# A change to a kernel

A Trainium2 kernel in raw Bass. Each change is traced through the code before it is run; then its result is given, and at the end why.

## The inputs

From the reference program:

~~~python
kernel_name = 'mk_vit_tower_d2_tok_img768_r4_1c9512'
~~~

The reference program's inputs, by name, type and shape:

~~~text
x: float32 [16, 3, 96, 96]
L0_tok_W_proj: float32 [192, 768]
L0_tok_b_proj: float32 [192]
L0_attn_gamma: float32 [192]
L0_attn_beta: float32 [192]
L0_attn_w_qkv: float32 [192, 2304]
L0_attn_w_out: float32 [768, 192]
L0_attn_b_out: float32 [192]
L0_ffn_w_in: float32 [1024, 192]
L0_ffn_g_in: float32 [192]
L0_ffn_w_out: float32 [192, 512]
L0_ffn_g_out: float32 [512]
L1_attn_qkv_weight: float32 [576, 192]
L1_attn_q_bias: float32 [192]
L1_attn_v_bias: float32 [192]
L1_attn_proj_weight: float32 [192, 192]
L1_attn_proj_bias: float32 [192]
L1_attn_ttt_lr_weight: float32 [12, 1, 192]
L1_attn_ttt_lr_bias: float32 [12, 1]
L1_attn_ttt_norm_weight: float32 [12, 16]
L1_attn_ttt_norm_bias: float32 [12, 16]
L1_attn_W1: float32 [12, 16, 16]
L1_attn_b1: float32 [12, 1, 16]
L1_ffn_gate_w: float32 [8, 192]
L1_ffn_w13: float32 [8, 1024, 192]
L1_ffn_w2: float32 [8, 192, 512]
L1_ffn_norm_w: float32 [8, 192]
~~~

## The kernel

This version passes the check below. Parts that the changes do not touch are left out, as marked.

~~~python
import math
from contextlib import ExitStack
import numpy as np
import concourse.bass as bass
from concourse import mybir
F32, BF16, F16, U32 = mybir.dt.float32, mybir.dt.bfloat16, mybir.dt.float16, mybir.dt.uint32
ALU, ACT, AX = mybir.AluOpType, mybir.ActivationFunctionType, mybir.AxisListType
B, NP, D = 16, 36, 192
T = B * NP
CPP = 768
KC = CPP // 128
NT = -(-T // 128)
HF = D // 2
AH, AD = 12, 64
HP = AH // 2
PAIRS = B // 2
FH = 512
TH, TD = 12, 16
G3 = 3
TT = -(-B // G3)
TR = G3 * NP
E, CAP = 8, int(math.ceil(1.25 * 2 * T / 8))
SH = CAP // 2
PARTS = ((0, 0), (0, 1), (1, 0))
MAGIC = 12582912.0
ROWS = {}
_at = 0
for _name, _n in [("vb", D), ("b_proj", D), ("lrb", TH), ("b_out", D), ("g_in", D), ("g_out", FH), ("pb", D),
                  ("tg", D), ("tb", D), ("b1", D)]:
    ROWS[_name] = (_at, _n)
    _at += _n
NROW = _at
def rows_of(i):
    return min(128, T - 128 * i)
def tower(nc, d, out):
    ctx = ExitStack()
    with ctx:
# ... lines 38 to 42 left out
        v_scr = nc.dram_tensor("v_scratch", (T, AH * 2 * AD), F16).ap()
        V_W, K_W, WQKV_W = B * HP * 128, HP * B * 72, 2 * 3 * AH * AD
        arenaV = sb("arena_v", [128, V_W])
        arenaK = sb("arena_k", [128, K_W + WQKV_W])
        Vbd = arenaV[0:72, :].bitcast(F16).rearrange("p (b h y c x) -> p b h y c x", b=B, h=HP, y=2, x=2)
        Kbd = arenaK[:, 0:K_W].bitcast(F16).rearrange("p (x h b c) -> p x h b c", x=2, h=HP, b=B)
        wqkv = arenaK[0:HF, K_W:].bitcast(F16).rearrange("p (x j n) -> p x j n", x=2, j=2)
# ... lines 50 to 61 left out
        arena = sb("arena_2", [128, A2W])
# ... lines 63 to 79 left out
        aoT = xpT
        x16 = carve([0], 2, 2, T, rows=HF, dt=F16)
        v_sb = carve(at, NT, AH, AD, 2, dt=F16)
        qT = carve(at, 2, HP, T + 64 - NP, dt=F16)
        woT = carve(at, 2, HP, D, dt=F16)
        P = carve(at, 3, 432)
        P16 = carve(at, 2, 2, 432, dt=F16)
        PT = carve(at, 2, 2, 768, rows=72, dt=F16)
# ... lines 88 to 160 left out
        tri, ones16 = sb("tri", [128, 128], F16), sb("ones16", [128, 128], F16)
        iota = sb("iota", [128, CAP], F16)
        iota8 = sb("iota8", [128, E])
        slot = sb("slot", [SH, 2])
        bmask = sb("bmask", [TR, G3])
        hsel = sb("hsel", [HF, 2, TH], F16)
# ... lines 167 to 173 stand in the diff
        wkn = sb("wkn", [HF, 2, D])
        w1s = sb("w1s", [HF, 2, TD])
        bdw1 = sb("bdw1", [HF + 1, 2, HF])
        wpj = sb("wpj", [HF, 2, D])
        gateT = sb("gateT", [HF, 2, E])
        st, mv = sb("st", [128, NT, 6]), sb("mv", [128, NT, 2])
        arg, rs, half_ = sb("arg", [128, 2 * NT]), sb("rs", [128, 2 * NT]), sb("mhalf", [128, 2 * NT])
        mx, sm, ri = sb("mx", [128, 2, AH]), sb("sm", [128, 2, AH]), sb("ri", [128, 2, AH])
        am, c1, qs = sb("am", [128, NT]), sb("c1", [128, NT]), sb("qs", [128, NT])
        am2, c2, ssq = sb("am2", [128, NT]), sb("c2", [128, NT]), sb("ssq", [128, NT])
        wsum, mw, sw, mwd = sb("wsum", [128, 2]), sb("mw", [128, 2]), sb("sw", [128, 2]), sb("mwd", [128, 2])
# ... lines 185 to 189 left out
        wmean = sb("wmean", [HF, 2])
# ... lines 191 to 193 left out
        ones, nmagic = sb("ones", [128, 1]), sb("nmagic", [128, 1])
# ... lines 195 to 204 left out
        zeroed, idb_made = sem("zeroed"), sem("identity_bf16")
        v_stored, vbd_loaded = sem("v_stored"), [sem(f"v_of_pair{p}_loaded") for p in range(PAIRS)]
        exped, rinved, normed, hbias = sem("exped"), sem("rinved"), sem("normed"), sem("hbias")
        x_round, q_ready, yg_done, sq_done, arg2, pow2, y_round, yi_done = (sem(n) for n in (
            "xi_rounded", "xi_quantised", "y_times_g", "ysq_done", "y_arg", "y_pow", "y_rounded", "yi_quantised"))
        wq_part, wq_sum, wq_done = sem("weight_sums"), sem("weights_rounded"), sem("weights_quantised")
# ... lines 211 to 214 left out
        x_hi, x_lo, wv_hi, wv_lo, wqk_hi, wqk_lo, wo_hi, wo_lo = (sem(n) for n in (
            "patch_hi", "patch_lo", "wv_hi", "wv_lo", "wqk_hi", "wqk_lo", "wo_hi", "wo_lo"))
        xn_hi, xn_lo, q_hi, k_hi, v_hi, p_hi, p_lo, ao_hi = (sem(n) for n in (
# ... lines 218 to 232 left out
        def plan(*key, at=None):
            if at is None:
                at = ring[1][ring[0] % len(ring[1])]
                ring[0] += 1
            use[key] = (at, count[at])
            count[at] += 1
        for i in range(NT):
            plan("embed", i)
        for i in range(NT):
            plan("xnT", i)
# ... lines 243 to 265 stand in the diff
            ("gate", i) for i in range(2, NT)]
        for key, i in FFN_ORDER:
            plan(key, i)
            if key == "gate":
                plan("up", i)
        plan("wz")
        for i in range(NT):
            plan("yiT", i)
            plan("down", i)
        for i in range(NT):
            plan("x1T", i)
        for n in range(2):
            for key in ("B", "A"):
                for t in range(3 * n, 3 * n + 3):
                    plan(key, t)
        for j in range(2):
            for n in range(2):
                plan("Q", j, n)
# ... lines 284 to 315 left out
        def claim(eng, *key):
            b, n = use[key]
            if n:
                eng.wait_ge(free[b], n)
            return bank[b]
        def wait_full(eng, *key):
            b, n = use[key]
            eng.wait_ge(full[b], n + 1)
            return bank[b]
        def wait_evac(eng, *key):
            b, n = use[key]
            eng.wait_ge(free[b], n + 1)
        def fills(ins, *key):
            ins.then_inc(full[use[key][0]], 1)
        def frees(ins, *key):
            ins.then_inc(free[use[key][0]], 1)
# ... lines 332 to 340 left out
            def then(self, ins):
                self.do(ins)
                self.settle()
        def expert_high(pool, e):
            if e == 0:
                wait_full(pool, "PV", PAIRS - 1)
# ... lines 347 to 350 left out
        def negate_high(act, e):
            act.wait_ge(ehi_loaded[e], 32)
            nc.scalar.activation(w13p[e][:, 1], w13p[e][:, 0], ACT.Copy, scale=-1.0).then_inc(negated, 1)
            nc.scalar.activation(w2p[e][:, 1], w2p[e][:, 0], ACT.Copy, scale=-1.0).then_inc(negated, 1)
# ... lines 355 to 360 left out
        def _(sp):
            def load(dst, name, src=None):
                sp.dma_start(dst, d[name] if src is None else src).then_inc(loaded(name), 16)
            for k in range(KC):
                sp.dma_start(xraw[:, k, :], d["xT"][:, k, :]).then_inc(loaded(f"x{k}"), 16)
                sp.dma_start(wpraw[:, k, :], d["wpT"][:, k, :]).then_inc(loaded(f"x{k}"), 16)
# ... lines 367 to 370 left out
            for name, o in (("wv", 2 * AH * AD), ("wk", AH * AD), ("wq", 0)):
                load(wqkvraw[:, :, o:o + AH * AD], name, d["wqkv"][:, :, o:o + AH * AD])
            load(stage13, "w_in")
            load(stage2[:], "w_out2")
# ... lines 375 to 380 left out
            for i in range(NT):
                r = rows_of(i)
                wait_evac(sp, "v", i, 0)
                wait_evac(sp, "v", i, 1)
                sp.dma_start(v_scr[128 * i:128 * i + r, :], v_sb[0:r, i].rearrange("p h c x -> p (h c x)")).then_inc(v_stored, 16)
            sp.wait_ge(v_stored, 16 * NT)
            sp.wait_ge(zeroed, 2)
            src = v_scr.rearrange("(b k) (h y n) -> y k b h n", k=NP, h=HP, y=2)
            for b in range(B):
# ... lines 390 to 396 stand in the diff
                sp.wait_ge(fin, i + 1)
                sp.dma_start(out[128 * i:128 * i + r, :], h[0:r, i, :]).then_inc(stored, 16)
            sp.wait_ge(stored, 16 * NT)
        @block.tensor
        def _(pe):
            mm, tr = nc.tensor.matmul, nc.tensor.transpose
            for i in range(NT):
                claim(pe, "embed", i)
            for k in range(KC):
                pe.wait_ge(x_lo, 2 * k + 2)
                for i in range(NT):
                    r = rows_of(i)
                    for n, (a_, w_) in enumerate(PARTS):
                        ins = mm(at_bank("embed", i)[0:r, 0:D], xpT[:, a_, k, 128 * i:128 * i + r], wp16[:, w_, k, :],
                                 start=k == 0 and n == 0, stop=k == KC - 1 and n == 2)
                    if k == KC - 1:
                        fills(ins, "embed", i)
            pe.wait_ge(loaded("idh"), 16)
            def x_transposed(key, ln, tiles=range(NT)):
                pe.wait_ge(loaded("idf"), 16)
                for i in tiles:
                    r = rows_of(i)
                    bk = claim(pe, key, i)
# ... lines 420 to 422 left out
                    fills(ins, key, i)
            x_transposed("xnT", 0)
            pe.wait_ge(wv_lo, 1)
            for i in range(NT):
                r = rows_of(i)
                pe.wait_ge(xn_lo, i + 1)
                for c in range(2):
                    bk = claim(pe, "v", i, c)
                    for n, (a_, w_) in enumerate(PARTS):
                        for j in range(2):
# ... lines 433 to 459 stand in the diff
                wait_evac(pe, "PV", min(PAIRS - 1, (128 * (i + 1) - 1) // 72))
                bk = claim(pe, "wo", i)
                for hp in range(HP):
                    for n, (a_, w_) in enumerate(PARTS):
# ... lines 464 to 480 stand in the diff
                        pe.wait_ge(ready, p + 1)
# ... lines 482 to 500 stand in the diff
            pe.wait_ge(idb_made, 1)
            def xi_transposed(i):
                r = rows_of(i)
                bk = claim(pe, "xiT", i)
                pe.wait_ge(q_ready, i + 1)
# ... lines 506 to 508 left out
                fills(ins, "xiT", i)
            def gate_up(i):
                r = rows_of(i)
                pe.wait_ge(wq_done, 2)
                wait_evac(pe, "xiT", i)
                for key, o in (("gate", FH), ("up", 0)):
                    bk = claim(pe, key, i)
                    for j in range(2):
                        ins = mm(bk[0:r, :], xiT[:, j, 128 * i:128 * i + r], wiq[:, j, o:o + FH], start=j == 0, stop=j == 1)
                    fills(ins, key, i)
# ... lines 519 to 543 left out
            pe.wait_ge(zeroed, 3)
# ... lines 545 to 732 left out
        def _(dve):
# ... lines 734 to 749 left out
            for k in range(KC):
                dve.wait_ge(x_hi, 2 * k + 2)
                v.tensor_tensor(xpT[:, 1, k, :], xraw[:, k, :], xpT[:, 0, k, :], ALU.subtract).then_inc(x_lo, 1)
                v.tensor_tensor(wp16[:, 1, k, :], wpraw[:, k, :], wp16[:, 0, k, :], ALU.subtract).then_inc(x_lo, 1)
# ... lines 754 to 764 left out
            v.tensor_tensor(wqkv[:, 1, :, 1536:], wqkvraw[:, :, 1536:], wqkv[:, 0, :, 1536:], ALU.subtract).then_inc(wv_lo, 1)
            for i in range(NT):
                r = rows_of(i)
                dve.wait_ge(xn_hi, i + 1)
                v.tensor_tensor(x16[:, 1, :, 128 * i:128 * i + r], xnT[:, :, 128 * i:128 * i + r],
                                x16[:, 0, :, 128 * i:128 * i + r], ALU.subtract).then_inc(xn_lo, 1)
            dve.wait_ge(loaded("w_in"), 16)
            dve.wait_ge(loaded("w_out2"), 16)
            v.tensor_reduce(wsum[0:HF, 0:1], stage13[:, :, :], AX.XY, ALU.add, apply_absolute_value=True).then_inc(wq_part, 1)
            v.tensor_reduce(wsum[:, 1:2], stage2[:, :, :], AX.XY, ALU.add, apply_absolute_value=True).then_inc(wq_part, 1)
            for i in range(NT):
                r = rows_of(i)
                for c in range(2):
                    bk = wait_full(dve, "v", i, c)
                    dve.wait_ge(v_hi, 2 * i + c + 1)
                    frees(v.tensor_tensor(v_sb[0:r, i, 6 * c:6 * c + 6, :, 1], bk[0:r, 0:384].rearrange("p (h c) -> p h c", h=6),
                                          v_sb[0:r, i, 6 * c:6 * c + 6, :, 0], ALU.subtract), "v", i, c)
            dve.wait_ge(loaded("idf"), 16)
            v.tensor_copy(idb[:], idf[:]).then_inc(idb_made, 1)
            bk = wait_full(dve, "wmean")
            st_.do(v.tensor_scalar(mw[:, 0:1], bk[:, 0:1], 1.0 / (2 * FH * D), 1e-5, ALU.mult, ALU.max))
            frees(v.tensor_scalar(mw[:, 1:2], bk[:, 1:2], 1.0 / (FH * D), 1e-5, ALU.mult, ALU.max), "wmean")
            st_.settle()
# ... lines 788 to 818 stand in the diff
                st_.then(v.tensor_reduce(wmean[:, :], w1s[:, :, :], AX.X, ALU.add))
                st_.then(v.tensor_scalar(wmean[:, :], wmean[:, :], 1.0 / TD, None, ALU.mult))
                st_.then(v.tensor_tensor(w1s[:, :, :], w1s[:, :, :], wmean[:, :].unsqueeze(2).broadcast_to([HF, 2, TD]), ALU.subtract))
                for j in range(2):
                    ins = v.tensor_tensor(bdw1[0:HF, j, :].rearrange("p (a b) -> p a b", b=TD),
                                          w1s[:, j, :].unsqueeze(1).broadcast_to([HF, HF // TD, TD]),
# ... lines 825 to 828 left out
                st_.do(v.tensor_tensor(wb[:, :, 0:D], wa[:, :, D:2 * D], wb[:, :, D:2 * D], ALU.subtract))
                st_.do(v.tensor_tensor(gam2[:], row("tg", TR), row("tg", TR), ALU.mult))
                st_.do(v.tensor_tensor(qbt[:], cols[:, 6:8], cols[:, 8:10], ALU.add))
                st_.do(v.tensor_tensor(rowb[:, 0:D], row("tb", TR), row("vb", TR), ALU.subtract))
                st_.do(v.tensor_reduce(b1m[:], row("b1", TR).rearrange("p (a b) -> p a b", b=TD), AX.X, ALU.add))
# ... lines 834 to 839 left out
                st_.then(v.tensor_tensor(b1c[:].rearrange("p (a b) -> p a b", b=TD), row("b1", TR).rearrange("p (a b) -> p a b", b=TD),
                                         b1m[:].unsqueeze(2).broadcast_to([TR, TH, TD]), ALU.subtract))
                st_.do(v.tensor_copy(rowb[:, D:2 * D], b1c[:]))
                v.tensor_copy(bdw1[HF:HF + 1, :, :].rearrange("p j n -> p (j n)"), b1c[HF:HF + 1, :]).then_inc(bdw1_done, 1)
            def residual(i):
                r = rows_of(i)
                bk = wait_full(dve, "wo", i)
                frees(v.tensor_tensor(h[0:r, i, :], bk[0:r, 0:D], h[0:r, i, :], ALU.add), "wo", i)
# ... lines 848 to 860 stand in the diff
                    st_.then(v.tensor_reduce(mx[:, s % 2, :], sv, AX.X, ALU.max))
                    if s >= 3:
# ... lines 863 to 892 stand in the diff
                st_.do(normalise(NT + i + 1, i, last=False))
            residual(4)
            for g0, g1 in ((0, 3), (3, NT)):
                c = slice(g0, g1)
                if g0:
# ... lines 898 to 904 left out
                for i in range(g0, g1):
                    r = rows_of(i)
                    st_.do(v.tensor_reduce(am[0:r, i:i + 1], xc[0:r, i, :], AX.X, ALU.max, apply_absolute_value=True))
                st_.settle()
                st_.then(v.tensor_scalar(am[:, c], am[:, c], 1e-5, None, ALU.max))
                st_.do(v.tensor_scalar(c1[:, c], am[:, c], mwd[:, 0:1], None, ALU.mult))
                st_.then(v.reciprocal(qs[:, c], am[:, c]))
                st_.then(v.tensor_scalar(qs[:, c], qs[:, c], 127.0, None, ALU.mult))
                for i in range(g0, g1):
                    r = rows_of(i)
                    v.tensor_scalar(xc[0:r, i, :], xc[0:r, i, :], qs[0:r, i:i + 1], MAGIC, ALU.mult, ALU.add).then_inc(x_round, 1)
            for s in range(NT + 4):
# ... lines 917 to 925 left out
                if 0 <= s - 2 < NT:
# ... lines 927 to 934 left out
                    v.tensor_scalar(sg[0:r, i % 4, :], sg[0:r, i % 4, :], qs[0:r, i:i + 1], MAGIC, ALU.mult, ALU.add).then_inc(y_round, 1)
# ... lines 936 to 944 left out
                if s == 7:
                    dve.wait_ge(tw_hi, 4)
                    v.tensor_tensor(wb16[:, 1], wb[:, :, :], wb16[:, 0], ALU.subtract).then_inc(tw_lo, 1)
# ... lines 948 to 1013 left out
            def rstd_spread(n):
# ... lines 1015 to 1019 left out
                v.tensor_tensor(e_[:, :, 1, :].rearrange("p t (h c) -> p t h c", c=TD), rb,
                                e_[:, :, 0, :].rearrange("p t (h c) -> p t h c", c=TD), ALU.subtract).then_inc(e_done, 1)
            for n in range(2):
# ... lines 1023 to 1047 left out
                v.tensor_tensor(G16[:, 3 * n:3 * n + 3, 1, :], GG[:, 3 * n:3 * n + 3, :], G16[:, 3 * n:3 * n + 3, 0, :],
                                ALU.subtract).then_inc(tt_glo, 1)
            for t in range(TT + 3):
# ... lines 1051 to 1057 left out
                if 0 <= u < TT:
# ... lines 1059 to 1063 left out
                    v.tensor_tensor(sq16[:, u % 2, 1, :], sqf[:, u % 2, :], sq16[:, u % 2, 0, :], ALU.subtract).then_inc(sq_lo, 1)
# ... lines 1065 to 1104 left out
            for i in range(NT):
                r = rows_of(i)
                v.tensor_scalar(xs[0:r, i, :], h[0:r, i, :], mv[0:r, i, 0:1], rs[0:r, NT + i:NT + i + 1],
                                ALU.subtract, ALU.mult).then_inc(xs_f, 1)
            bk = wait_full(dve, "logits")
            dve.wait_ge(zeroed, 6)
# ... lines 1111 to 1119 left out
            v.tensor_tensor(wts[:, :, 0], top[:, :, 1], top[:, :, 0], ALU.subtract).then_inc(lam, 1)
# ... lines 1121 to 1145 left out
            v.tensor_tensor(cwp[:, :, :, 1], cw[:], cwp[:, :, :, 0], ALU.subtract).then_inc(cw_done, 1)
# ... lines 1147 to 1177 left out
            def z_split(e):
# ... lines 1179 to 1182 left out
                v.tensor_tensor(zp[:, 1], zf[:, :, :], zp[:, 0], ALU.subtract).then_inc(z_done, 1)
                st_.then(v.tensor_tensor(cws[:, e % 2, :], cwx[:, e % 2, :, 0], cwx[:, e % 2, :, 1], ALU.add))
            onehots(0)
            for s in range(E + 1):
# ... lines 1187 to 1193 left out
                if s >= 1:
# ... lines 1195 to 1205 left out
                    v.tensor_tensor(yp[:, 1], yf[:, :, :], yp[:, 0], ALU.subtract).then_inc(yp_done, 1)
                if s < E:
# ... lines 1208 to 1220 left out
                    v.tensor_tensor(actp[:, 1], actf[:, :, :], actp[:, 0], ALU.subtract).then_inc(act_done, 1)
# ... lines 1222 to 1227 left out
        def _(act):
# ... lines 1229 to 1233 left out
            for k in range(KC):
                act.wait_ge(loaded(f"x{k}"), 32)
                a(xpT[:, 0, k, :], xraw[:, k, :], ACT.Copy).then_inc(x_hi, 1)
                a(wp16[:, 0, k, :], wpraw[:, k, :], ACT.Copy).then_inc(x_hi, 1)
            act.wait_ge(loaded("cols"), 16)
            act.wait_ge(loaded("wv"), 16)
            a(wqkv[:, 0, :, 1536:], wqkvraw[:, :, 1536:], ACT.Copy).then_inc(wv_hi, 1)
            act.wait_ge(loaded("wk"), 16)
            a(wqkv[:, 0, :, 768:1536], wqkvraw[:, :, 768:1536], ACT.Copy).then_inc(wqk_hi, 1)
            for i in range(NT):
                r = rows_of(i)
                bk = wait_full(act, "xnT", i)
                for j in range(2):
                    ins = a(xnT[:, j, 128 * i:128 * i + r], bk[0:HF, 128 * j:128 * j + r], ACT.Identity,
                            scale=cols[:, j:j + 1], bias=cols[:, 2 + j:3 + j])
                frees(ins, "xnT", i)
                wait_evac(act, "xnT", i)
                a(x16[:, 0, :, 128 * i:128 * i + r], xnT[:, :, 128 * i:128 * i + r], ACT.Copy).then_inc(xn_hi, 1)
            act.wait_ge(loaded("wq"), 16)
            a(wqkv[:, 0, :, 0:768], wqkvraw[:, :, 0:768], ACT.Copy).then_inc(wqk_hi, 1)
            for i in range(NT):
                r = rows_of(i)
                for c in range(2):
# ... lines 1257 to 1303 stand in the diff
                act.wait_ge(loaded(name), 16)
            a(wa16[:, 0], wa[:, :, :], ACT.Copy).then_inc(tw_hi, 1)
            a(wpj16[:, 0], wpj[:, :, :], ACT.Copy).then_inc(tw_hi, 1)
            def xi_quantised(tiles):
                for i in tiles:
                    r = rows_of(i)
                    act.wait_ge(x_round, i + 1)
                    a(xi[0:r, i, :], xc[0:r, i, :], ACT.Identity, bias=nmagic[0:r, 0:1]).then_inc(q_ready, 1)
                for i in tiles:
                    r = rows_of(i)
                    bk = wait_full(act, "xiT", i)
                    frees(a(xiT[:, :, 128 * i:128 * i + r],
                            bk[0:HF, :].bitcast(BF16)[:, 0:256].rearrange("p (j n) -> p j n", j=2)[:, :, 0:r], ACT.Copy), "xiT", i)
            xi_quantised(range(3))
            for s in range(NT + 3):
# ... lines 1319 to 1337 left out
                if 0 <= s - 2 < NT:
# ... lines 1339 to 1342 left out
                    a(yi[0:r, i % 2, :], sg[0:r, i % 4, :], ACT.Identity, bias=nmagic[0:r, 0:1]).then_inc(yi_done, 1)
                if s == 0:
                    act.wait_ge(bdw1_done, 2)
                    a(base16[:, 0], bdw1[:, :, :], ACT.Copy).then_inc(tw_hi, 1)
                if s == 6:
                    wait_evac(act, "wz")
                    act.wait_ge(loaded("lrT"), 16)
                    a(wb16[:, 0], wb[:, :, :], ACT.Copy).then_inc(tw_hi, 1)
            for i in range(NT):
                r = rows_of(i)
                bk = wait_full(act, "x1T", i)
                a(xnp[:, 0, :, 128 * i:128 * i + r], bk[0:HF, 0:256].rearrange("p (j n) -> p j n", j=2)[:, :, 0:r],
                  ACT.Copy).then_inc(x1_hi, 1)
            def k_high(t):
# ... lines 1357 to 1359 left out
                a(K16[:, t % 3, 0, :], bk[0:TR, 0:D], ACT.Copy).then_inc(k1_hi, 1)
# ... lines 1361 to 1373 left out
            def gradient_high(n):
                act.wait_ge(tt_g, n + 1)
                a(G16[:, 3 * n:3 * n + 3, 0, :], GG[:, 3 * n:3 * n + 3, :], ACT.Copy).then_inc(tt_ghi, 1)
# ... lines 1377 to 1388 left out
            act.wait_ge(zeroed, 5)
            for j in range(2):
                for n in range(2):
                    bk = wait_full(act, "Q", j, n)
                    a(q16[0:HF, 0, j, 288 * n:288 * n + 288], bk[0:HF, 0:288], ACT.Identity, bias=cols[:, 8 + j:9 + j])
                    a(qtb[:, j, 288 * n:288 * n + 288], bk[0:HF, 0:288], ACT.Identity, bias=qbt[:, j:j + 1]).then_inc(q1_hi, 1)
# ... lines 1395 to 1398 left out
            def w_high(t):
# ... lines 1400 to 1403 left out
                a(W16[t % 2][:, 0], Wt[:, t % 2], ACT.Copy).then_inc(w_hi, 1)
            def z_high(u):
                bk = wait_full(act, "Z", u)
                z = bk[0:HF, 0:2 * TR]
                a(zT[:, u], z.rearrange("p (j n) -> p j n", j=2), ACT.Copy).then_inc(z_copied, 1)
# ... lines 1409 to 1439 left out
            for i in range(NT):
                r = rows_of(i)
                act.wait_ge(xs_f, i + 1)
                a(xsp[0:r, 0, i, :], xs[0:r, i, :], ACT.Copy).then_inc(xs_hi, 1)
            act.wait_ge(lam, 1)
            a(wts[:, :, 1], wts[:, :, 0], ACT.Exp).then_inc(ex1, 1)
            table(ACT.Silu)
            negate_high(act, 4)
            for s in range(E):
# ... lines 1449 to 1473 left out
                a(actp[:, 0], actf[:, :, :], ACT.Copy).then_inc(acth, 1)
        @block.gpsimd
        def _(pool):
# ... lines 1477 to 1486 left out
            g.memset(arenaK[:, 0:K_W], 0.0).then_inc(zeroed, 1)
# ... lines 1488 to 1491 left out
            def weight_low(n, w, w16):
                pool.wait_ge(tw_hi, n + 1)
                g.tensor_tensor(w16[:, 1], w[:, :, :], w16[:, 0], ALU.subtract).then_inc(tw_lo, 1)
            for i in range(NT):
                power(ln_arg, i + 1, i, 0, ln_pow)
            for n in range(2):
                pool.wait_ge(wqk_hi, n + 1)
                o = slice(768 - 768 * n, 1536 - 768 * n)
                g.tensor_tensor(wqkv[:, 1, :, o], wqkvraw[:, :, o], wqkv[:, 0, :, o], ALU.subtract).then_inc(wqk_lo, 1)
            pool.wait_ge(wqk_lo, 2)
            pool.wait_ge(wv_lo, 1)
            wait_full(pool, "embed", NT - 1)
            g.memset(arenaV[0:72, :], 0.0).then_inc(zeroed, 1)
# ... lines 1505 to 1508 left out
                ins = g.tensor_tensor(h[0:r, i, :], h[0:r, i, :], row("b_out", r), ALU.add)
                if i < NT - 1:
                    st_.do(ins)
            ins.then_inc(hbias, 1)
            for p in range(PAIRS):
# ... lines 1514 to 1520 stand in the diff
            for i in range(NT):
                power(ln_arg, NT + i + 1, i, 0, ln_pow)
            weight_low(0, wa, wa16)
            weight_low(1, wpj, wpj16)
            for e in range(1, E - 1):
# ... lines 1526 to 1537 left out
            g.memset(xnp[:, :, :, T:], 0.0).then_inc(zeroed, 1)
# ... lines 1539 to 1548 left out
            ins.then_inc(zeroed, 1)
            for t in range(TT):
                wait_evac(pool, "A", t)
                for x, done in enumerate((km_hi, km_lo)):
                    g.tensor_tensor(Km[t][:, x, :, :, 0:HF],
                                    K16[:, t % 3, x, :].rearrange("p (j n) -> p j n", j=2).unsqueeze(1).broadcast_to([TR, G3, 2, HF]),
                                    bmask[:, :].unsqueeze(2).unsqueeze(3).broadcast_to([TR, G3, 2, HF]), ALU.mult).then_inc(done, 1)
                if t == 0:
# ... lines 1557 to 1559 left out
                    g.memset(q16[HF:HF + 1, 0, :, :], 1.0).then_inc(zeroed, 1)
                    pool.wait_ge(zeroed, 5)
                if t == 2:
                    expert_low(pool, 1)
            for t in range(TT):
# ... lines 1565 to 1567 left out
                g.tensor_tensor(W16[t % 2][:, 1], Wt[:, t % 2], W16[t % 2][:, 0], ALU.subtract).then_inc(w_lo, 1)
# ... lines 1569 to 1576 left out
            for i in range(NT):
# ... lines 1578 to 1581 left out
                if i == 1:
                    wait_full(pool, "proj", NT - 1)
                    st_.then(g.memset(lg[:], 0.0))
                    g.memset(posf[:], 0.0).then_inc(zeroed, 1)
# ... lines 1586 to 1607 left out
        "wqkv": tiles(x["L0_attn_w_qkv"], HF),
# ... lines 1609 to 1643 left out
~~~

## The check

Each version is built for the chip and then run in the instruction-level simulator with its race detector on. The run must end, and the outputs must be finite and agree with the reference within bounds. A version can fail by a data race, a semaphore race, a deadlock, NaN or inf, wrong values, a read of memory that it has not written, or a refusal by the build. The simulator fills memory that was never written with NaN and refuses most reads of bytes that still belong to an earlier tile.

## Change 1, to the kernel above

~~~diff
--- before.py
+++ after.py
@@ -167,7 +167,7 @@
         bd = sb("bd", [HF + 1, HF])
         stage_a, stage2 = sb("stage_a", [128, 4 * FH]), sb("stage2", [128, 4, D])
         stage13 = stage_a[0:HF, :].rearrange("p (j n) -> p j n", j=2)
-        woraw = stage_a[:, 0:HP * D].rearrange("p (k n) -> p k n", k=HP)
+        woraw = arenaK[:, K_W:K_W + HP * D].rearrange("p (k n) -> p k n", k=HP)
         wiq, w2q = sb("wiq", [HF, 2, 2 * FH], BF16), sb("w2q", [128, 4, D], BF16)
         wa = sb("wa", [HF, 2, 2 * D])
         wb = sb("wb", [HF, 2, 2 * D + TH])
@@ -243,23 +243,26 @@
         for i in range(NT):
             for c in range(2):
                 plan("v", i, c)
+        plan("wmean")
         for hp in range(HP):
-            if hp == 0:
-                plan("wmean")
-            for n in range(2):
-                plan("k", hp, n)
-            for n in range(2):
-                plan("q", hp, n)
-        for s in range(PAIRS + 3):
-            if s < PAIRS:
-                plan("S", s)
-            if 0 <= s - 2 < PAIRS:
-                plan("PT", s - 2, 0)
-                plan("PT", s - 2, 1)
+            plan("k", hp, 0)
+            plan("q", hp, 0)
+        plan("S", 0)
+        for s in range(PAIRS + 4):
+            if 0 <= s - 4:
+                plan("PV", s - 4)
             if 0 <= s - 3 < PAIRS:
-                plan("PV", s - 3)
+                plan("PT", s - 3, 0)
+                plan("PT", s - 3, 1)
+            if s + 1 < PAIRS:
+                plan("S", s + 1)
+            if s < 3:
+                for hp in (2 * s, 2 * s + 1):
+                    plan("k", hp, 1)
+                    plan("q", hp, 1)
             if s >= PAIRS:
-                plan("wo", s - PAIRS)
+                if s < PAIRS + 3:
+                    plan("wo", s - PAIRS)
         for i in range(3, NT):
             plan("wo", i)
         FFN_ORDER = [("xiT", 0), ("xiT", 1), ("xiT", 2), ("gate", 0), ("gate", 1), ("xiT", 3), ("xiT", 4)] + [
@@ -390,7 +393,7 @@
                 for y_ in range(2):
                     sp.dma_start(Vbd[NP * y_:NP * y_ + NP, b, :, y_].rearrange("p h c x -> p h (c x)"),
                                  src[y_, :, b]).then_inc(vbd_loaded[b // 2], 16)
-            sp.wait_ge(wq_done, 2)
+            wait_full(sp, "q", HP - 1, 1)
             load(woraw, "woT")
             for i in range(NT):
                 r = rows_of(i)
@@ -433,27 +436,23 @@
                             ins = mm(bk[0:r, 0:384], x16[:, a_, j, 128 * i:128 * i + r],
                                      wqkv[:, w_, j, 1536 + 384 * c:1536 + 384 * c + 384], start=n + j == 0, stop=n == 2 and j == 1)
                     fills(ins, "v", i, c)
+            bk = claim(pe, "wmean")
+            pe.wait_ge(wq_part, 2)
+            pe.wait_ge(zeroed, 1)
+            mm(bk[:, 0:1], ones[0:HF, :].broadcast_to([HF, 128]), wsum[0:HF, 0:1], start=True, stop=True)
+            ins = mm(bk[:, 1:2], ones[:, :].broadcast_to([128, 128]), wsum[:, 1:2], start=True, stop=True)
+            fills(ins, "wmean")
+            def keys_queries(hp, n):
+                for key, o in (("k", AH * AD), ("q", 0)):
+                    bk = claim(pe, key, hp, n)
+                    pe.wait_ge(wqk_lo, 1 if key == "k" else 2)
+                    for m, (a_, w_) in enumerate(PARTS):
+                        for j in range(2):
+                            ins = mm(bk[:, 0:288], wqkv[:, w_, j, o + 128 * hp:o + 128 * hp + 128],
+                                     x16[:, a_, j, 288 * n:288 * n + 288], start=m + j == 0, stop=m == 2 and j == 1)
+                    fills(ins, key, hp, n)
             for hp in range(HP):
-                if hp == 0:
-                    bk = claim(pe, "wmean")
-                    pe.wait_ge(wq_part, 2)
-                    pe.wait_ge(zeroed, 1)
-                    mm(bk[:, 0:1], ones[0:HF, :].broadcast_to([HF, 128]), wsum[0:HF, 0:1], start=True, stop=True)
-                    ins = mm(bk[:, 1:2], ones[:, :].broadcast_to([128, 128]), wsum[:, 1:2], start=True, stop=True)
-                    fills(ins, "wmean")
-                for key, o in (("k", AH * AD), ("q", 0)):
-                    for n in range(2):
-                        bk = claim(pe, key, hp, n)
-                        pe.wait_ge(wqk_lo, 1 if key == "k" else 2)
-                        for m, (a_, w_) in enumerate(PARTS):
-                            for j in range(2):
-                                ins = mm(bk[:, 0:288], wqkv[:, w_, j, o + 128 * hp:o + 128 * hp + 128],
-                                         x16[:, a_, j, 288 * n:288 * n + 288], start=m + j == 0, stop=m == 2 and j == 1)
-                        fills(ins, key, hp, n)
-            for hp in range(HP):
-                for n in range(2):
-                    wait_evac(pe, "k", hp, n)
-                    wait_evac(pe, "q", hp, n)
+                keys_queries(hp, 0)
             def output_projection(i):
                 pe.wait_ge(wo_lo, 1)
                 r = rows_of(i)
@@ -464,17 +463,35 @@
                         ins = mm(bk[0:r, 0:D], aoT[:, a_, hp, 128 * i:128 * i + r], woT[:, w_, hp, :],
                                  start=hp + n == 0, stop=hp == HP - 1 and n == 2)
                 fills(ins, "wo", i)
-            for s in range(PAIRS + 3):
-                if s < PAIRS:
-                    bk = claim(pe, "S", s)
+            def scores(p):
+                if p % 4 == 0:
+                    for hp in range(HP):
+                        wait_evac(pe, "k", hp, p // 4)
+                        wait_evac(pe, "q", hp, p // 4)
+                bk = claim(pe, "S", p)
+                for x in range(2):
+                    b = 2 * p + x
+                    for hp in range(HP):
+                        for n, (a_, w_) in enumerate(PARTS):
+                            ins = mm(bk[64 * x:64 * x + 64, 72 * hp:72 * hp + 72], qT[:, a_, hp, NP * b:NP * b + 64],
+                                     Kbd[:, w_, hp, b, :], start=n == 0, stop=n == 2)
+                fills(ins, "S", p)
+            def values(p):
+                wait_evac(pe, "PT", p, 0)
+                wait_evac(pe, "PT", p, 1)
+                pe.wait_ge(vbd_loaded[p], 16 * 4)
+                bk = claim(pe, "PV", p)
+                for hp in range(HP):
                     for x in range(2):
-                        b = 2 * s + x
-                        for hp in range(HP):
-                            for n, (a_, w_) in enumerate(PARTS):
-                                ins = mm(bk[64 * x:64 * x + 64, 72 * hp:72 * hp + 72], qT[:, a_, hp, NP * b:NP * b + 64],
-                                         Kbd[:, w_, hp, b, :], start=n == 0, stop=n == 2)
-                    fills(ins, "S", s)
-                p = s - 2
+                        for n, (a_, w_) in enumerate(PARTS):
+                            ins = mm(bk[:, 72 * hp + NP * x:72 * hp + NP * x + NP], Vbd[:, 2 * p + x, hp].rearrange("p y c x -> p (y c) x")[:, :, w_],
+                                     PT[:, p % 2, a_, 128 * hp + 64 * x:128 * hp + 64 * x + NP], start=n == 0, stop=n == 2)
+                fills(ins, "PV", p)
+            scores(0)
+            for s in range(PAIRS + 4):
+                if 0 <= s - 4:
+                    values(s - 4)
+                p = s - 3
                 if 0 <= p < PAIRS:
                     for c, ready in enumerate((p_hi, p_lo)):
                         bk = claim(pe, "PT", p, c)
@@ -482,19 +499,12 @@
                         for hp in range(HP):
                             ins = tr(bk[0:72, :].bitcast(F16)[:, 128 * hp:128 * hp + 128], P16[:, p % 2, c, 72 * hp:72 * hp + 72], idh[:])
                         fills(ins, "PT", p, c)
-                p = s - 3
-                if 0 <= p < PAIRS:
-                    wait_evac(pe, "PT", p, 0)
-                    wait_evac(pe, "PT", p, 1)
-                    pe.wait_ge(vbd_loaded[p], 16 * 4)
-                    bk = claim(pe, "PV", p)
-                    for hp in range(HP):
-                        for x in range(2):
-                            for n, (a_, w_) in enumerate(PARTS):
-                                ins = mm(bk[:, 72 * hp + NP * x:72 * hp + NP * x + NP], Vbd[:, 2 * p + x, hp].rearrange("p y c x -> p (y c) x")[:, :, w_],
-                                         PT[:, p % 2, a_, 128 * hp + 64 * x:128 * hp + 64 * x + NP], start=n == 0, stop=n == 2)
-                    fills(ins, "PV", p)
-                if s >= PAIRS:
+                if s + 1 < PAIRS:
+                    scores(s + 1)
+                if s < 3:
+                    for hp in (2 * s, 2 * s + 1):
+                        keys_queries(hp, 1)
+                if PAIRS <= s < PAIRS + 3:
                     output_projection(s - PAIRS)
             for i in range(3, NT):
                 output_projection(i)
@@ -788,31 +798,23 @@
             wait_evac(dve, "wmean")
             st_.do(v.reciprocal(sw[:], mw[:]))
             st_.then(v.tensor_scalar(mwd[:], mw[:], 1.0 / 127.0, None, ALU.mult))
+            def kq_low(hp, n):
+                bk = wait_full(dve, "k", hp, n)
+                dve.wait_ge(k_hi, HP * n + hp + 1)
+                for x in range(2):
+                    o = slice(64 * x, 64 * x + 64)
+                    ins = v.tensor_tensor(Kbd[o, 1, hp, 8 * n:8 * n + 8, NP * x:NP * x + NP],
+                                          bk[o, 0:288].rearrange("p (b k) -> p b k", k=NP),
+                                          Kbd[o, 0, hp, 8 * n:8 * n + 8, NP * x:NP * x + NP], ALU.subtract)
+                frees(ins, "k", hp, n)
+                bk = wait_full(dve, "q", hp, n)
+                dve.wait_ge(q_hi, HP * n + hp + 1)
+                o = slice(288 * n, 288 * n + 288)
+                frees(v.scalar_tensor_tensor(out=qT[:, 1, hp, o], in0=bk[:, 0:288], scalar=AD ** -0.5,
+                                             in1=qT[:, 0, hp, o], op0=ALU.mult, op1=ALU.subtract), "q", hp, n)
+            dve.wait_ge(zeroed, 1)
             for hp in range(HP):
-                if hp == 2:
-                    st_.then(v.tensor_scalar(stage2[:], stage2[:], sw[:, 1:2], 1.0, ALU.mult, ALU.min))
-                    v.tensor_scalar(stage2[:], stage2[:], -1.0, MAGIC, ALU.max, ALU.add).then_inc(wq_sum, 1)
-                if hp == 3:
-                    st_.then(v.tensor_scalar(stage13[:], stage13[:], sw[0:HF, 0:1], 1.0, ALU.mult, ALU.min))
-                if hp == 4:
-                    v.tensor_scalar(stage13[:], stage13[:], -1.0, MAGIC, ALU.max, ALU.add).then_inc(wq_sum, 1)
-                for n in range(2):
-                    bk = wait_full(dve, "k", hp, n)
-                    if n == 0:
-                        dve.wait_ge(zeroed, 1)
-                    dve.wait_ge(k_hi, 2 * hp + n + 1)
-                    for x in range(2):
-                        o = slice(64 * x, 64 * x + 64)
-                        ins = v.tensor_tensor(Kbd[o, 1, hp, 8 * n:8 * n + 8, NP * x:NP * x + NP],
-                                              bk[o, 0:288].rearrange("p (b k) -> p b k", k=NP),
-                                              Kbd[o, 0, hp, 8 * n:8 * n + 8, NP * x:NP * x + NP], ALU.subtract)
-                    frees(ins, "k", hp, n)
-                for n in range(2):
-                    bk = wait_full(dve, "q", hp, n)
-                    dve.wait_ge(q_hi, 2 * hp + n + 1)
-                    o = slice(288 * n, 288 * n + 288)
-                    frees(v.scalar_tensor_tensor(out=qT[:, 1, hp, o], in0=bk[:, 0:288], scalar=AD ** -0.5,
-                                                 in1=qT[:, 0, hp, o], op0=ALU.mult, op1=ALU.subtract), "q", hp, n)
+                kq_low(hp, 0)
             def ttt_weights():
                 for name in ("w1s", "bd", "wvT", "wa", "bmask"):
                     dve.wait_ge(loaded(name), 16)
@@ -848,13 +850,14 @@
                 wait_evac(dve, "wo", i)
                 stats(i, 1.0 + 1e-6, 1e-11)
             dve.wait_ge(hbias, 1)
-            for s in range(PAIRS + 3):
-                p = s - 2
+            for s in range(PAIRS + 4):
+                p = s - 1
                 if 0 <= p < PAIRS:
+                    dve.wait_ge(exped, p + 1)
+                    st_.then(v.tensor_reduce(sm[:, p % 2, :], P[:, p % 3, :].rearrange("p (h k) -> p h k", k=NP), AX.X, ALU.add))
                     if p >= 2:
-                        wait_full(dve, "PT", p - 2, 1)
-                    dve.wait_ge(p_hi, p + 1)
-                    v.tensor_tensor(P16[:, p % 2, 1, :], P[:, p % 3, :], P16[:, p % 2, 0, :], ALU.subtract).then_inc(p_lo, 1)
+                        dve.wait_ge(normed, p - 1)
+                    v.reciprocal(ri[:, p % 2, :], sm[:, p % 2, :]).then_inc(rinved, 1)
                 if s < PAIRS:
                     bk = wait_full(dve, "S", s)
                     sv = bk[:, 0:432].rearrange("p (h k) -> p h k", k=NP)
@@ -863,30 +866,33 @@
                         dve.wait_ge(p_lo, s - 2)
                     frees(v.tensor_tensor(P[:, s % 3, :].rearrange("p (h k) -> p h k", k=NP), sv,
                                           mx[:, s % 2, :].unsqueeze(2).broadcast_to([128, AH, NP]), ALU.subtract), "S", s)
-                p = s - 1
-                if 0 <= p < PAIRS:
-                    dve.wait_ge(exped, p + 1)
-                    st_.then(v.tensor_reduce(sm[:, p % 2, :], P[:, p % 3, :].rearrange("p (h k) -> p h k", k=NP), AX.X, ALU.add))
-                    if p >= 2:
-                        dve.wait_ge(normed, p - 1)
-                    v.reciprocal(ri[:, p % 2, :], sm[:, p % 2, :]).then_inc(rinved, 1)
                 p = s - 2
                 if 0 <= p < PAIRS:
-                    bk = wait_full(dve, "PT", p, 1)
                     if p >= 2:
-                        wait_full(dve, "PV", p - 2)
-                    frees(v.tensor_copy(PT[:, p % 2, 1, :], bk[0:72, :].bitcast(F16)[:, 0:768]), "PT", p, 1)
-                p = s - 3
-                if 0 <= p < PAIRS:
+                        wait_full(dve, "PT", p - 2, 1)
+                    dve.wait_ge(p_hi, p + 1)
+                    v.tensor_tensor(P16[:, p % 2, 1, :], P[:, p % 3, :], P16[:, p % 2, 0, :], ALU.subtract).then_inc(p_lo, 1)
+                if s < 3:
+                    for hp in (2 * s, 2 * s + 1):
+                        kq_low(hp, 1)
+                p = s - 4
+                if 0 <= p:
                     bk = wait_full(dve, "PV", p)
                     dve.wait_ge(ao_hi, p + 1)
                     o = slice(72 * p, 72 * p + 72)
                     frees(v.tensor_tensor(aoT[:, 1, :, o], bk[:, 0:432].rearrange("p (h q) -> p h q", h=HP), aoT[:, 0, :, o],
                                           ALU.subtract), "PV", p)
-                if s == 9:
+                if s == 3:
+                    st_.then(v.tensor_scalar(stage2[:], stage2[:], sw[:, 1:2], 1.0, ALU.mult, ALU.min))
+                    v.tensor_scalar(stage2[:], stage2[:], -1.0, MAGIC, ALU.max, ALU.add).then_inc(wq_sum, 1)
+                if s == 4:
+                    st_.then(v.tensor_scalar(stage13[:], stage13[:], sw[0:HF, 0:1], 1.0, ALU.mult, ALU.min))
+                if s == 5:
+                    v.tensor_scalar(stage13[:], stage13[:], -1.0, MAGIC, ALU.max, ALU.add).then_inc(wq_sum, 1)
+                if s == PAIRS + 1:
                     ttt_weights()
-                if s >= PAIRS + 1:
-                    residual(s - PAIRS - 1)
+                if s >= PAIRS + 2:
+                    residual(s - PAIRS - 2)
             residual(2)
             residual(3)
             for i in range(3):
@@ -1257,47 +1263,55 @@
                     bk = wait_full(act, "v", i, c)
                     a(v_sb[0:r, i, 6 * c:6 * c + 6, :, 0], bk[0:r, 0:384].rearrange("p (h c) -> p h c", h=6),
                       ACT.Copy).then_inc(v_hi, 1)
+            def kq_high(hp, n):
+                bk = wait_full(act, "k", hp, n)
+                for x in range(2):
+                    o = slice(64 * x, 64 * x + 64)
+                    ins = a(Kbd[o, 0, hp, 8 * n:8 * n + 8, NP * x:NP * x + NP],
+                            bk[o, 0:288].rearrange("p (b k) -> p b k", k=NP), ACT.Copy)
+                ins.then_inc(k_hi, 1)
+                bk = wait_full(act, "q", hp, n)
+                a(qT[:, 0, hp, 288 * n:288 * n + 288], bk[:, 0:288], ACT.Copy, scale=AD ** -0.5).then_inc(q_hi, 1)
             act.wait_ge(zeroed, 1)
             for hp in range(HP):
-                if hp == 4:
-                    act.wait_ge(wq_sum, 1)
-                    a(w2q[:], stage2[:], ACT.Identity, bias=nmagic[:, 0:1]).then_inc(wq_done, 1)
-                for n in range(2):
-                    bk = wait_full(act, "k", hp, n)
-                    for x in range(2):
-                        o = slice(64 * x, 64 * x + 64)
-                        ins = a(Kbd[o, 0, hp, 8 * n:8 * n + 8, NP * x:NP * x + NP],
-                                bk[o, 0:288].rearrange("p (b k) -> p b k", k=NP), ACT.Copy)
-                    ins.then_inc(k_hi, 1)
-                for n in range(2):
-                    bk = wait_full(act, "q", hp, n)
-                    a(qT[:, 0, hp, 288 * n:288 * n + 288], bk[:, 0:288], ACT.Copy, scale=AD ** -0.5).then_inc(q_hi, 1)
-            act.wait_ge(wq_sum, 2)
-            a(wiq[:], stage13[:], ACT.Identity, bias=nmagic[0:HF, 0:1]).then_inc(wq_done, 1)
-            for s in range(PAIRS + 3):
-                if s < PAIRS:
-                    wait_evac(act, "S", s)
-                    a(P[:, s % 3, :], P[:, s % 3, :], ACT.Exp).then_inc(exped, 1)
+                kq_high(hp, 0)
+            for s in range(PAIRS + 4):
                 p = s - 2
+                if 0 <= p < PAIRS:
+                    act.wait_ge(normed, p + 1)
+                    if p >= 2:
+                        wait_full(act, "PT", p - 2, 0)
+                    a(P16[:, p % 2, 0, :], P[:, p % 3, :], ACT.Copy).then_inc(p_hi, 1)
+                p = s - 4
+                if 0 <= p:
+                    bk = wait_full(act, "PV", p)
+                    a(aoT[:, 0, :, 72 * p:72 * p + 72], bk[:, 0:432].rearrange("p (h q) -> p h q", h=HP),
+                      ACT.Copy).then_inc(ao_hi, 1)
+                p = s - 3
                 if 0 <= p < PAIRS:
                     if p >= 2:
                         wait_full(act, "PV", p - 2)
                     bk = wait_full(act, "PT", p, 0)
                     frees(a(PT[:, p % 2, 0, :], bk[0:72, :].bitcast(F16)[:, 0:768], ACT.Copy), "PT", p, 0)
-                p = s - 1
-                if 0 <= p < PAIRS:
-                    act.wait_ge(normed, p + 1)
-                    if p >= 2:
-                        wait_full(act, "PT", p - 2, 0)
-                    a(P16[:, p % 2, 0, :], P[:, p % 3, :], ACT.Copy).then_inc(p_hi, 1)
+                if s < PAIRS:
+                    wait_evac(act, "S", s)
+                    a(P[:, s % 3, :], P[:, s % 3, :], ACT.Exp).then_inc(exped, 1)
                 p = s - 3
                 if 0 <= p < PAIRS:
-                    bk = wait_full(act, "PV", p)
-                    a(aoT[:, 0, :, 72 * p:72 * p + 72], bk[:, 0:432].rearrange("p (h q) -> p h q", h=HP),
-                      ACT.Copy).then_inc(ao_hi, 1)
-                if s == 4:
+                    bk = wait_full(act, "PT", p, 1)
+                    frees(a(PT[:, p % 2, 1, :], bk[0:72, :].bitcast(F16)[:, 0:768], ACT.Copy), "PT", p, 1)
+                if s < 3:
+                    for hp in (2 * s, 2 * s + 1):
+                        kq_high(hp, 1)
+                if s == 5:
                     act.wait_ge(loaded("woT"), 16)
                     a(woT[:, 0], woraw, ACT.Copy).then_inc(wo_hi, 1)
+                if s == 6:
+                    act.wait_ge(wq_sum, 1)
+                    a(w2q[:], stage2[:], ACT.Identity, bias=nmagic[:, 0:1]).then_inc(wq_done, 1)
+                if s == 8:
+                    act.wait_ge(wq_sum, 2)
+                    a(wiq[:], stage13[:], ACT.Identity, bias=nmagic[0:HF, 0:1]).then_inc(wq_done, 1)
             negate_high(act, 0)
             table(ACT.Silu)
             for name in ("wa", "wpj"):
@@ -1514,7 +1528,7 @@
                 pool.wait_ge(rinved, p + 1)
                 pv = P[:, p % 3, :].rearrange("p (h k) -> p h k", k=NP)
                 g.tensor_tensor(pv, pv, ri[:, p % 2, :].unsqueeze(2).broadcast_to([128, AH, NP]), ALU.mult).then_inc(normed, 1)
-                if p == 4:
+                if p == 6:
                     pool.wait_ge(wo_hi, 1)
                     g.tensor_tensor(woT[:, 1], woraw, woT[:, 0], ALU.subtract).then_inc(wo_lo, 1)
             expert_high(pool, 0)
~~~

### Trace

1. The hunks, in order.
 - Buffers: `woraw` leaves `stage_a` for `arenaK[:, K_W:K_W + HP * D]`.
 - Plan: k and q are split into halves n=0 and n=1, the n=1 half moves into s=0..2, PT and PV come one trip later, and the loop has 12 trips.
 - SP: the wait `wq_done >= 2` becomes `wait_full(sp, "q", HP - 1, 1)`.
 - PE: `keys_queries`, `scores` and `values` are made, and the global k/q evacuation wait is split by `p // 4`.
 - DVE: `kq_low`; the softmax order changes; the stage2/stage13 rounding moves to s=3, 4, 5.
 - ACT: `kq_high`; order changes; woT high at s=5, w2q at s=6, wiq at s=8.
 - Pool: woT low moves from p=4 to p=6.

2. `woraw` space. `HP * D` is 6*192 = 1152 fp32 words. The region after K_W has WQKV_W = 2*3*768 = 4608 words, so it fits. It overlays wqkv on rows 0..95. Can the DMA overwrite live weights? The last reader of wqkv is the matmul group q(5,1), whose `fills` raises full. The skill's TensorE page has matmuls complete in program order, so full there covers k(5,1) and all earlier readers. The DVE and Pool splits that read wqkv come before the matmuls through wv_lo and wqk_lo. SP waits for that full count before `load(woraw, "woT")`, which closes it.

3. `woraw` readers. ACT at s=5 waits `loaded("woT")` at 16. Pool at p=6 waits `wo_hi >= 1`, which follows that load. Dropping the `wq_done` wait is harmless, since stage_a no longer receives the DMA. Whoever reuses this part of arenaK later is largely in left-out lines.

4. Plan against PE order. Plan at trip s: PV(s-4), PT(s-3, 0 and 1), S(s+1), k/q n=1, wo(s-8). PE at trip s: `values(s - 4)`, transposes for s-3, `scores(s + 1)`, `keys_queries(hp, 1)`, `output_projection(s - PAIRS)`. Trip 0: S1, k01, q01, k11, q11 in both. Trip 5: PV1, PT2, S6. Trip 11: PV7 only, as `PAIRS <= s < PAIRS + 3` excludes wo. The orders agree.

5. Bank waits and deadlock. The ring contents are left out; at most 8 banks exist. Numbering from wmean=0: k/q n=0 are 1..12, S0 is 13, S1 14, k01..q11 15..18, S2 19, k21..q31 20..23, S3 24, k41..q51 25..28, PT0 29 and 30, S4 31, PV0 32. With 8 banks, k31 (22) needs S1 freed. DVE frees it at its s=1 after `exped >= 1`, and ACT gives that at s=0. k51 (27) needs S2, freed at DVE s=2 before `p_hi >= 1`. ACT gives p_hi 1 at the head of its s=2 after normed 1, which Pool gives after rinved 1 from DVE s=1. No cycle appears for 8 banks.

6. Semaphore thresholds. `k_hi >= HP * n + hp + 1`: ACT order is hp 0..5 at n=0, then hp 0..5 at n=1, so k(2,1) is increment 9 = 6+2+1. The q count is the same. wq_sum 1 comes at DVE s=3 and 2 at s=5; ACT waits at s=6 and s=8. These agree.

7. The split wait in `scores`:
 `if p % 4 == 0:` ... `wait_evac(pe, "q", hp, p // 4)`.
 At p=0 the n=0 half of every hp is evacuated; at p=4 the n=1 half. Half n covers qT columns 288n..288n+287, that is batches 8n..8n+7 of 36 columns. The Kbd operand reads batch b alone, inside its half. The qT operand is `qT[:, a_, hp, NP * b:NP * b + 64]`: 64 columns, not 36. By hand:
 - p=0, b=0 and 1: 0..63 and 36..99.
 - p=2, b=5: 180..243, inside half 0.
 - p=3, b=6: 216..279, inside.
 - p=3, b=7: 252..315. Columns 288..315 belong to half 1.
 - p=7, b=15: 540..603, the padded tail; its filling is in left-out lines.

8. Does anything order S(3) after the half-1 writes? `scores(3)` is called at PE s=2 through `scores(s + 1)`. Since 3 % 4 is not 0, it has only `claim(pe, "S", 3)`. With an 8-bank ring, index 24 waits for index 16, q(0,1). That orders hp 0 only. For hp=3, q(3,1) is index 23, issued just before S3. Its writers are ACT `a(qT[:, 0, hp, 288 * n:288 * n + 288], ...)` and DVE `scalar_tensor_tensor(out=qT[:, 1, hp, o], ...)` with o = 288..575. They start once q(3,1) is full, and PE does not wait for them before reading qT[:, a_, 3, 252:316]. PE's next evacuation wait on q(3,1) is in `scores(4)` at s=3. So ACT and DVE writes and a PE read of the same SBUF bytes are unordered.

9. Could the reverse order hold, with the write after S3? ACT's kq_high(3,1) at s=1 waits only full of q(3,1) and its own earlier work, which includes evacuation of S1. None of this waits on S3. The same holds for hp=2. The removed loop waited for all k and q, both halves, before any S, so the spill-over was covered there.

10. hp=4 and 5 in `scores(3)`. Their q n=1 matmuls follow S3 on PE, so the writes are ordered after the read, but the columns 288..315 read there hold no q. Whether those bytes of arena_2 were written by an earlier phase is in left-out lines. If never written, that is a read of memory that the version has not written, a failure that the check names; the read feeds rows 100..127 of bank S3. Those rows are query padding: `values` uses only NP columns from 64*x in PT. Were the bytes finite, the useful output would be unaffected.

11. Remaining places. P slot s%3 at DVE waits `p_lo >= s - 2`, covering the user p=s-3. ri at p waits `normed >= p - 1`. P16 high waits for PT(p-2,0) full and low for PT(p-2,1). PT high at p waits PV(p-2) full; the DVE wait that went with PT low is no longer needed, as ACT now writes both halves in order after that wait. wo(0) at s=8 needs PV1 evacuated, which DVE does at s=5. `residual(0)` at s=10 follows wo(0). These close.

12. Weighing. The weights overlay is closed by `wait_full(sp, "q", HP - 1, 1)`. The 64-column query window of batch 7 crosses into half 1 with no wait, an unordered SBUF read and write on every schedule for hp=2 and 3. The possible unwritten read for hp=4 and 5 depends on unseen lines and comes later in the same loop. Useful values would probably survive, but the race detector is expected to report the qT access first.

Verdict before the run: it fails with a data race (chance of passing: 7 in 100).

### Result

The version failed with a data race.

~~~text
RaceCondition: Single-core race (core 0)
READ(arena_2) without proper synchronization with prior op WRITE(arena_2) which is Activation instruction #69, but this READ is only synchronized with Activation instructions through #65.
Prior Instruction I-4716 : ACT Activation wait:S[bank1_filled]>=6 out=[dt.float16@arena_2_set+16088:[[32000, 128], [1, 288]]] in=[dt.float32@bank1_set:[[512, 128], [1, 288]], 0, 0.125, 0] func=ActivationFunctionType.Copy  update:S[q_hi]++1
Current Instruction I-656 :  PE Matmult out=[dt.float32@bank4_set+32912:[[512, 64], [1, 72]]] in=[dt.float16@arena_k_set+2808:[[23040, 128], [1, 72]], dt.float16@arena_2_set+16052:[[32000, 128], [1, 64]]] start_tensor_calc=True stop_tensor_calc=False tile_size=(128, 64) tile_position=(0, 64) 
~~~

## Trying a fix

Steps 7 to 9 found this. Offsets 16088 and 16052 are hp=2, columns 288 and 252: ACT's q(2,1) write and batch 7's query read. The q half served first must cover columns 0..315; waiting instead would need k/q matmuls moved ahead of `scores(3)`.

~~~diff
--- before.py
+++ after.py
@@ -23,4 +23,5 @@
 SH = CAP // 2
 PARTS = ((0, 0), (0, 1), (1, 0))
+QSPAN = ((0, T // 2 + 64 - NP), (T // 2 + 64 - NP, T))
 MAGIC = 12582912.0
 ROWS = {}
@@ -447,8 +448,9 @@
                     bk = claim(pe, key, hp, n)
                     pe.wait_ge(wqk_lo, 1 if key == "k" else 2)
+                    lo, hi = QSPAN[n] if key == "q" else (288 * n, 288 * n + 288)
                     for m, (a_, w_) in enumerate(PARTS):
                         for j in range(2):
-                            ins = mm(bk[:, 0:288], wqkv[:, w_, j, o + 128 * hp:o + 128 * hp + 128],
-                                     x16[:, a_, j, 288 * n:288 * n + 288], start=m + j == 0, stop=m == 2 and j == 1)
+                            ins = mm(bk[:, 0:hi - lo], wqkv[:, w_, j, o + 128 * hp:o + 128 * hp + 128],
+                                     x16[:, a_, j, lo:hi], start=m + j == 0, stop=m == 2 and j == 1)
                     fills(ins, key, hp, n)
             for hp in range(HP):
@@ -810,6 +812,7 @@
                 bk = wait_full(dve, "q", hp, n)
                 dve.wait_ge(q_hi, HP * n + hp + 1)
-                o = slice(288 * n, 288 * n + 288)
-                frees(v.scalar_tensor_tensor(out=qT[:, 1, hp, o], in0=bk[:, 0:288], scalar=AD ** -0.5,
+                lo, hi = QSPAN[n]
+                o = slice(lo, hi)
+                frees(v.scalar_tensor_tensor(out=qT[:, 1, hp, o], in0=bk[:, 0:hi - lo], scalar=AD ** -0.5,
                                              in1=qT[:, 0, hp, o], op0=ALU.mult, op1=ALU.subtract), "q", hp, n)
             dve.wait_ge(zeroed, 1)
@@ -1272,5 +1275,6 @@
                 ins.then_inc(k_hi, 1)
                 bk = wait_full(act, "q", hp, n)
-                a(qT[:, 0, hp, 288 * n:288 * n + 288], bk[:, 0:288], ACT.Copy, scale=AD ** -0.5).then_inc(q_hi, 1)
+                lo, hi = QSPAN[n]
+                a(qT[:, 0, hp, lo:hi], bk[:, 0:hi - lo], ACT.Copy, scale=AD ** -0.5).then_inc(q_hi, 1)
             act.wait_ge(zeroed, 1)
             for hp in range(HP):
~~~

The first q half now writes columns 0..315, all that `scores(0)` to `scores(3)` read, and the wait at p=0 covers it. The second writes 316..575, waited for at p=4. A bank holds 512 fp32 against 316, and no count or issue order changes. This also fills the columns step 10 doubted. The remaining risk is a second fault in left-out lines, such as a later reuse of `arenaK` where `woraw` now lies. Chance of passing: 80 in 100.

The patched version passed the check.

The run confirms the build, the simulated order and the values of the patched version; it was not run on a chip. The patch cures the fault: every query column that `scores(0)` to `scores(3)` read now belongs to the half waited for at p=0. The split and its overlap stay. The halves are merely uneven for q, 316 columns and 260. The try's remark on waiting instead is true of all six hp. For hp=2 and 3, whose q n=1 matmuls already come before `scores(3)`, waiting there for q(2,1) and q(3,1) to be evacuated would order the reads with no matmul moved, but hp=4 and 5 would still be read before their columns 288..315 hold q. That wait was not run.

## Why change 1 failed

The deciding rule is the message's: the read needs a wait that covers the write. The Trainium skill's architecture page agrees that engines synchronize only through semaphores. Before the change, PE waited for the evacuation of every k and q, both halves, before any S, so the wide query window was covered.

On a chip the order is equally absent, but the affected query columns land in rows 100..127, which `values` does not take. Finite stale bytes would likely be harmless; how the PE transpose treats NaN there is not run, so harm is unclear.

The trace in hindsight. The forecast was right. Steps 7 to 9 decided it and hold. Step 8's "orders hp 0 only" holds for that one claim alone: the earlier claim of k(3,1) waits for S1 to be freed, which DVE does after `kq_low(1, 1)`, so hp 1 is ordered too, as "through #65" shows.

Step 5 rested on an assumed 8-bank ring. The printed banks agree: q(2,1) is index 21 in bank 1 and S3 is index 24 in bank 4. The run of the failing version stopped at the race, but the patched version has the same claims, waits and order and ran to its end, which bears out step 5's finding of no cycle.

Step 10's possible second fault, hp=4 and 5 read before their columns 288..315 hold q, rested on left-out lines and is not run. The patched version lacks it, because each n=0 q write now reaches column 315.

To carry over. When a wait for all of a buffer is split into waits per half, compare each reader's full access width, padding columns included, with the half's boundary, especially for the last batch before it.
